# Mixer start-up: table loads moved to the ScalarE queue, weight loads reordered on SP, and the first image's token load brought forward

A Trainium2 kernel in raw Bass, reviewed for correctness before it was run.

## The reference

~~~python
import numpy as np
import jax
import jax.numpy as jnp
def _softmax(x, axis=-1):
    return jax.nn.softmax(x, axis=axis)
def _gelu(x):
    return jax.nn.gelu(x, approximate=True)
def _silu(x):
    return jax.nn.silu(x)
def _sigmoid(x):
    return jax.nn.sigmoid(x)
def _layernorm(x, axis=-1, eps=1e-5):
    m = jnp.mean(x, axis=axis, keepdims=True)
    v = jnp.var(x, axis=axis, keepdims=True)
    return (x - m) / jnp.sqrt(v + eps)
def _scatter_add(tgt, idx, src, axis=0):
    return tgt.at[idx].add(src)
def _segment_sum(src, seg, n):
    return jax.ops.segment_sum(src, seg, n)
kernel_name = 'mk_conv_attn_hybrid_d2_conv_nhwc96_eedcf0'
def setup_inputs(seed: int = 0):
    np.random.seed(seed)
    _w = jnp.asarray
    def _rec_inputs():
        import jax
        import jax.numpy as jnp
        _gk = jax.random.key(seed)
        x = -0.0003305 + 1 * jax.random.normal(jax.random.fold_in(_gk, 1), (64, 55, 55, 96), jnp.float32)
        return x
    x = _rec_inputs()
    def _L0_conv_setup():
        import jax, jax.numpy as jnp
        import numpy as np
        B, R, C, CH, N = (64, 55, 55, 96, 25)
        def _nonoverlap_mask(n):
            m = np.zeros((n, n), dtype=np.float32)
            idx = np.arange(0, n, 3)
            m[np.ix_(idx, idx)] = 1.0
            m[n // 2, n // 2] = 0.0
            return jnp.asarray(m)
        key = jax.random.key(seed)
        k1, k2, k3 = jax.random.split(key, 3)
        x = jax.random.normal(k1, (B, R, C, CH), dtype=jnp.float32)
        raw_kernel = jax.random.normal(k2, (CH, N, N), dtype=jnp.float32) * (1.0 / N)
        bias = jax.random.normal(k3, (CH,), dtype=jnp.float32) * 0.01
        return {'x': x, 'raw_kernel': raw_kernel, 'bias': bias}
    _L0_conv_all = _L0_conv_setup()
    _L0_conv_in = {k: v for k, v in _L0_conv_all.items() if k in ('raw_kernel', 'bias', )}
    del _L0_conv_all
    def _L1_attn_setup():
        import jax, jax.numpy as jnp
        import numpy as np
        B, N, C, H = (32, 4096, 96, 192)
        EPS = 1e-05
        def _bn(v, gamma, beta, mean, var):
            return (v - mean) * (gamma / jnp.sqrt(var + EPS)) + beta
        key = jax.random.key(seed)
        ks = jax.random.split(key, 8)
        s = 0.05
        return {'x': jax.random.normal(ks[0], (B, N, C), dtype=jnp.float32), 'w1': jax.random.normal(ks[1], (H, C), dtype=jnp.float32) * s, 'bn1_gamma': jnp.ones((H,), jnp.float32), 'bn1_beta': jnp.zeros((H,), jnp.float32), 'bn1_mean': jnp.zeros((H,), jnp.float32), 'bn1_var': jnp.ones((H,), jnp.float32), 'r': jax.random.normal(ks[2], (H, H), dtype=jnp.float32) * s, 'i': jax.random.normal(ks[3], (H, H), dtype=jnp.float32) * s, 'rb': jax.random.normal(ks[4], (H,), dtype=jnp.float32) * s, 'ib': jax.random.normal(ks[5], (H,), dtype=jnp.float32) * s, 'w2': jax.random.normal(ks[6], (C, H), dtype=jnp.float32) * s, 'bn2_gamma': jnp.ones((C,), jnp.float32), 'bn2_beta': jnp.zeros((C,), jnp.float32), 'bn2_mean': jnp.zeros((C,), jnp.float32), 'bn2_var': jnp.ones((C,), jnp.float32)}
    _L1_attn_all = _L1_attn_setup()
    _L1_attn_in = {k: v for k, v in _L1_attn_all.items() if k in ('w1', 'bn1_gamma', 'bn1_beta', 'bn1_mean', 'bn1_var', 'r', 'i', 'rb', 'ib', 'w2', 'bn2_gamma', 'bn2_beta', 'bn2_mean', 'bn2_var', )}
    del _L1_attn_all
    def _L1_ffn_setup():
        import jax, jax.numpy as jnp
        import numpy as np
        def _float_quantize(x, exp_bits, man_bits):
            bias = 2 ** (exp_bits - 1) - 1
            _, e = jnp.frexp(x)
            e = e - 1
            e = jnp.maximum(e, 1 - bias)
            scale = jnp.exp2((e - man_bits).astype(x.dtype))
            q = jnp.round(x / scale) * scale
            max_val = jnp.asarray((2.0 - 2.0 ** (-man_bits)) * 2.0 ** bias, x.dtype)
            q = jnp.where(jnp.abs(q) > max_val, jnp.sign(q) * jnp.inf, q)
            return jnp.where(x == 0, jnp.zeros_like(x), q)
        EXP_MUL, MAN_MUL = (5, 2)
        EXP_ACC, MAN_ACC = (5, 10)
        q_mul = lambda x: _float_quantize(x, EXP_MUL, MAN_MUL)
        q_acc = lambda x: _float_quantize(x, EXP_ACC, MAN_ACC)
        def _qlinear(x, W, b):
            y = q_acc(jnp.einsum('bsk,nk->bsn', q_mul(x), q_mul(W)))
            return q_acc(y + q_mul(b))
        key = jax.random.key(seed)
        ks = jax.random.split(key, 5)
        n_embd, hidden = (96, 4 * 96)
        B, S = (16, 4096)
        s_in = 1.0 / np.sqrt(n_embd)
        s_h = 1.0 / np.sqrt(hidden)
        return {'x': jax.random.normal(ks[0], (B, S, n_embd), jnp.float32), 'W1': jax.random.normal(ks[1], (hidden, n_embd), jnp.float32) * s_in, 'b1': jax.random.normal(ks[2], (hidden,), jnp.float32) * s_in, 'W2': jax.random.normal(ks[3], (n_embd, hidden), jnp.float32) * s_h, 'b2': jax.random.normal(ks[4], (n_embd,), jnp.float32) * s_h}
    _L1_ffn_all = _L1_ffn_setup()
    _L1_ffn_in = {k: v for k, v in _L1_ffn_all.items() if k in ('W1', 'b1', 'W2', 'b2', )}
    del _L1_ffn_all
    return {
        "x": x,
        "L0_conv_raw_kernel": _L0_conv_in["raw_kernel"],
        "L0_conv_bias": _L0_conv_in["bias"],
        "L1_attn_w1": _L1_attn_in["w1"],
        "L1_attn_bn1_gamma": _L1_attn_in["bn1_gamma"],
        "L1_attn_bn1_beta": _L1_attn_in["bn1_beta"],
        "L1_attn_bn1_mean": _L1_attn_in["bn1_mean"],
        "L1_attn_bn1_var": _L1_attn_in["bn1_var"],
        "L1_attn_r": _L1_attn_in["r"],
        "L1_attn_i": _L1_attn_in["i"],
        "L1_attn_rb": _L1_attn_in["rb"],
        "L1_attn_ib": _L1_attn_in["ib"],
        "L1_attn_w2": _L1_attn_in["w2"],
        "L1_attn_bn2_gamma": _L1_attn_in["bn2_gamma"],
        "L1_attn_bn2_beta": _L1_attn_in["bn2_beta"],
        "L1_attn_bn2_mean": _L1_attn_in["bn2_mean"],
        "L1_attn_bn2_var": _L1_attn_in["bn2_var"],
        "L1_ffn_W1": _L1_ffn_in["W1"],
        "L1_ffn_b1": _L1_ffn_in["b1"],
        "L1_ffn_W2": _L1_ffn_in["W2"],
        "L1_ffn_b2": _L1_ffn_in["b2"],
    }
def reference(x, L0_conv_raw_kernel, L0_conv_bias, L1_attn_w1, L1_attn_bn1_gamma, L1_attn_bn1_beta, L1_attn_bn1_mean, L1_attn_bn1_var, L1_attn_r, L1_attn_i, L1_attn_rb, L1_attn_ib, L1_attn_w2, L1_attn_bn2_gamma, L1_attn_bn2_beta, L1_attn_bn2_mean, L1_attn_bn2_var, L1_ffn_W1, L1_ffn_b1, L1_ffn_W2, L1_ffn_b2):
    import jax
    import jax.numpy as jnp
    def _L0_conv_ref(x, raw_kernel, bias):
        import jax, jax.numpy as jnp
        import numpy as np
        B, R, C, CH, N = (64, 55, 55, 96, 25)
        def _nonoverlap_mask(n):
            m = np.zeros((n, n), dtype=np.float32)
            idx = np.arange(0, n, 3)
            m[np.ix_(idx, idx)] = 1.0
            m[n // 2, n // 2] = 0.0
            return jnp.asarray(m)
        ch, n, _ = raw_kernel.shape
        kernel = raw_kernel * _nonoverlap_mask(n)
        k = kernel.transpose(1, 2, 0)[:, :, None, :]
        lat = jax.lax.conv_general_dilated(x, k, window_strides=(1, 1), padding='SAME', dimension_numbers=('NHWC', 'HWIO', 'NHWC'), feature_group_count=ch)
        out = lat * x + bias
        return out + x
    def _L1_attn_ref(x, w1, bn1_gamma, bn1_beta, bn1_mean, bn1_var, r, i, rb, ib, w2, bn2_gamma, bn2_beta, bn2_mean, bn2_var):
        import jax, jax.numpy as jnp
        import numpy as np
        B, N, C, H = (32, 4096, 96, 192)
        EPS = 1e-05
        def _bn(v, gamma, beta, mean, var):
            return (v - mean) * (gamma / jnp.sqrt(var + EPS)) + beta
        h = jnp.einsum('bnc,hc->bnh', x, w1)
        h = jax.nn.relu(_bn(h, bn1_gamma, bn1_beta, bn1_mean, bn1_var))
        X = jnp.fft.fft(h, axis=1, norm='ortho')
        rd = jnp.diagonal(r)
        idg = jnp.diagonal(i)
        xr = jax.nn.relu(X.real * rd - X.imag * idg + rb)
        xi = jax.nn.relu(X.imag * rd + X.real * idg + ib)
        y = jnp.fft.ifft(xr + 1j * xi, axis=1, norm='ortho').real.astype(jnp.float32)
        o = jnp.einsum('bnh,ch->bnc', y, w2)
        return _bn(o, bn2_gamma, bn2_beta, bn2_mean, bn2_var)
    def _L1_ffn_ref(x, W1, b1, W2, b2):
        import jax, jax.numpy as jnp
        import numpy as np
        def _float_quantize(x, exp_bits, man_bits):
            bias = 2 ** (exp_bits - 1) - 1
            _, e = jnp.frexp(x)
            e = e - 1
            e = jnp.maximum(e, 1 - bias)
            scale = jnp.exp2((e - man_bits).astype(x.dtype))
            q = jnp.round(x / scale) * scale
            max_val = jnp.asarray((2.0 - 2.0 ** (-man_bits)) * 2.0 ** bias, x.dtype)
            q = jnp.where(jnp.abs(q) > max_val, jnp.sign(q) * jnp.inf, q)
            return jnp.where(x == 0, jnp.zeros_like(x), q)
        EXP_MUL, MAN_MUL = (5, 2)
        EXP_ACC, MAN_ACC = (5, 10)
        q_mul = lambda x: _float_quantize(x, EXP_MUL, MAN_MUL)
        q_acc = lambda x: _float_quantize(x, EXP_ACC, MAN_ACC)
        def _qlinear(x, W, b):
            y = q_acc(jnp.einsum('bsk,nk->bsn', q_mul(x), q_mul(W)))
            return q_acc(y + q_mul(b))
        h = jax.nn.relu(_qlinear(x, W1, b1))
        y = _qlinear(h, W2, b2)
        return y
    def _gn(v, G=32, eps=1e-5):
        B_, H_, W_, C_ = v.shape
        g = v.reshape(B_, H_, W_, G, C_ // G)
        m = jnp.mean(g, axis=(1, 2, 4), keepdims=True)
        s = jnp.var(g, axis=(1, 2, 4), keepdims=True)
        return ((g - m) / jnp.sqrt(s + eps)).reshape(v.shape)
    def _ln_c(v, eps=1e-6):
        m = jnp.mean(v, axis=-1, keepdims=True)
        s = jnp.var(v, axis=-1, keepdims=True)
        return (v - m) / jnp.sqrt(s + eps)
    def _ln_t(v, eps=1e-5):
        m = jnp.mean(v, axis=-1, keepdims=True)
        s = jnp.var(v, axis=-1, keepdims=True)
        return (v - m) / jnp.sqrt(s + eps)
    def _to_tokens(v):
        B_, H_, W_, C_ = v.shape
        return v.reshape(B_, H_ * W_, C_)
    def _from_tokens(t, like):
        return t.reshape(like.shape)
    x = _L0_conv_ref(x, L0_conv_raw_kernel, L0_conv_bias)
    t = _to_tokens(x)
    t = t + _L1_attn_ref(_ln_t(t), L1_attn_w1, L1_attn_bn1_gamma, L1_attn_bn1_beta, L1_attn_bn1_mean, L1_attn_bn1_var, L1_attn_r, L1_attn_i, L1_attn_rb, L1_attn_ib, L1_attn_w2, L1_attn_bn2_gamma, L1_attn_bn2_beta, L1_attn_bn2_mean, L1_attn_bn2_var)
    t = t + _L1_ffn_ref(_ln_t(t), L1_ffn_W1, L1_ffn_b1, L1_ffn_W2, L1_ffn_b2)
    x = _from_tokens(t, x)
    return x
_drawn_inputs = setup_inputs
def setup_inputs(seed=0):
    import zlib
    import numpy as np
    out = dict(_drawn_inputs(seed))
    spreads = {'L1_attn_bn1_gamma': (1.0, 0.6),
     'L1_attn_bn1_beta': (0.0, 0.442),
     'L1_attn_bn1_mean': (0.0, 0.45),
     'L1_attn_bn1_var': (1.0, 0.6),
     'L1_attn_bn2_gamma': (1.0, 0.2),
     'L1_attn_bn2_beta': (0.0, 0.1),
     'L1_attn_bn2_mean': (0.0, 0.1),
     'L1_attn_bn2_var': (1.0, 0.2)}
    factors = {'L1_attn_i': 4.27, 'L1_attn_ib': 3.026}
    for name, (base, spread) in spreads.items():
        noise = np.random.default_rng([zlib.crc32(name.encode()), seed]).standard_normal(out[name].shape)
        drawn = base * np.exp(spread * noise) if base else spread * noise
        out[name] = jnp.asarray(drawn.astype(out[name].dtype))
    for name, factor in factors.items():
        out[name] = (out[name] * factor).astype(out[name].dtype)
    return out
~~~

## The kernel before

This version passed the check below.

Parts that the change does not touch are left out, as marked.

~~~python
from contextlib import ExitStack
import numpy as np
import concourse.bass as bass
from concourse import mybir
ALU = mybir.AluOpType
ACT = mybir.ActivationFunctionType
F32 = mybir.dt.float32
F16 = mybir.dt.float16
F8 = mybir.dt.float8e5
B = 64
R = 55
C = 96
H = 192
HH = H // 2
F = 384
FM = F // 128
RAWK = 25
KT = 9
DIL = 3
BN_EPS = 1e-5
LN_EPS = 1e-5
GR = 6
GC = 19
GP = GR * GC
HALO = KT // 2
TROWS = GR + GR + HALO
TW = TROWS * GC
CG = 3
NG = C // CG
RING = 5
BANKS = 8
TOEP_CH = 12
WIDTH = 96
UNITS = ([(1, 13 * n, min(13, B - 13 * n)) for n in range(5)]
# ... lines 35 to 71 left out
U = 121
S = 25
N = U * S
KH = U // 2 + 1
PAIRS_K = (KH + 1) // 2
SLOTS = PAIRS_K + 1
M = 4 * SLOTS
Q = 4 * S
NS = 8
CHUNKS = NS * B
CHUNK = (0, 4, 7, 10, 13, 16, 19, 22, 25)
MIXED = (0, 4, 8, 12, 16, 20, 24, 28, 31)
GROUP = (0, 8, 16, 24, 31)
PART = (0, 5, 10, 15, 20, 25)
JC = 4
KC = 8
TOK = JC * U
AR = 3
XR = 3
OR = 3
SCALE = -2
TURN = -1
GATE = 10
JOIN = 12
MIX = 14
INV = 15
ROWS = 29
RES = 30
NORM = 39
TURN2 = 40
UP = 41
DOWN = 42
FIRST = -9
LAST = CHUNKS + DOWN + 1
# ... lines 106 to 141 left out
def conv_stage(nc, xh, bands, cb, x1):
    with ExitStack() as ctx:
        def sb(name, shape, dt=F32):
            return ctx.enter_context(nc.sbuf_tensor(name, shape, dt))
        def sem(name):
            return ctx.enter_context(nc.semaphore(name))
# ... lines 148 to 151 left out
        ps = [ctx.enter_context(nc.psum_tensor(f"cps{s}", [128, 512], F32)) for s in range(BANKS)]
# ... lines 153 to 170 left out
        @block.sync
        def _(sp):
            for u, unit in enumerate(UNITS):
                size = size_of(unit)
                for g in range(NG):
                    n = u * NG + g
                    if n >= RING:
                        sp.wait_ge(gated, n - RING + 1)
                    at = offsets[u] + g * 128 * size
                    sp.dma_start(xin[n % RING][:, 0:size],
                                 xh[at:at + 128 * size].rearrange("(p n) -> p n", p=128)).then_inc(x_in[n % RING], 16)
        @block.scalar
        def _(act):
            act.dma_start(cbias[:, :], cb.rearrange("(a c) -> a c", a=1).broadcast_to([128, C])).then_inc(cb_in, 16)
            for k in range(C // TOEP_CH):
                act.dma_start(toep[:, k * TOEP_CH:(k + 1) * TOEP_CH, :],
                              bands[:, k * TOEP_CH:(k + 1) * TOEP_CH, :]).then_inc(toep_in[k], 16)
            for u, unit in enumerate(UNITS):
                yr, b0, ni = unit
                act.wait_ge(biased, (u + 1) * NG)
                o = xout[u % 2][:, 0:columns_of(unit), :].rearrange("p (q b x) c -> p q b (x c)", b=ni, x=DIL)
                for q in range(blocks_of(yr)):
                    for r in rows_of(unit, q):
                        y = DIL * (q * GR + r) + yr
                        dst = x1[b0:b0 + ni, y, 0:DIL * (GC - 1), :].rearrange("b (j x) c -> j b (x c)", x=DIL)
                        act.dma_start(dst, o[r * GC:r * GC + GC - 1, q, :, :]).then_inc(x_out[u % 2], 16)
                    nr = len(rows_of(unit, q))
                    y0 = DIL * q * GR + yr
                    dst = x1[b0:b0 + ni, y0:y0 + DIL * (nr - 1) + 1:DIL, R - 1, :].rearrange("b r c -> r b c")
                    act.dma_start(dst, o[GC - 1:GC - 1 + GC * (nr - 1) + 1:GC, q, :, 0:C]).then_inc(x_out[u % 2], 16)
            for s in range(2):
                act.wait_ge(x_out[s], 16 * stored_before(len(UNITS) + (len(UNITS) + s) % 2))
        @block.vector
        def _(dve):
            def add_bias(n):
# ... lines 206 to 208 left out
                zs = xout[u % 2][0:GP, 0:cols, g * CG:(g + 1) * CG]
                cbg = cbias[0:GP, g * CG:(g + 1) * CG].unsqueeze(1).broadcast_to([GP, cols, CG])
                nc.vector.tensor_tensor(zs, zs, cbg, ALU.add).then_inc(biased, 1)
            dve.wait_ge(cb_in, 16)
# ... lines 213 to 228 left out
        def _(pe):
            for u, unit in enumerate(UNITS):
# ... lines 231 to 233 left out
                for g in range(NG):
                    n = u * NG + g
                    if u == 0 and g % (TOEP_CH // CG) == 0:
                        pe.wait_ge(toep_in[g * CG // TOEP_CH], 16)
                    pe.wait_ge(x_in[n % RING], 16 * (n // RING + 1))
# ... lines 239 to 252 left out
def mixer_stage(nc, x1, p, a_d, g_d, out):
    with ExitStack() as ctx:
        def sb(name, shape, dt=F32):
            return ctx.enter_context(nc.sbuf_tensor(name, shape, dt))
        def sem(name):
            return ctx.enter_context(nc.semaphore(name))
        fa = sb("fa", [U, M])
        fb = sb("fb", [Q, PAIRS_K, Q])
        ib = sb("ib", [Q, PAIRS_K, Q])
        ia = sb("ia", [M, U])
        ident = sb("ident", [128, 128])
        w1t = sb("w1t", [C + 1, H])
        w2t = sb("w2t", [HH + 1, 2, C])
# ... lines 266 to 270 left out
        w1q = sb("w1q", [C, F], F8)
        w2q = sb("w2q", [128, FM, C], F8)
        b1q = sb("b1q", [128, FM])
        b2q = sb("b2q", [U, C], F16)
        tok = [sb(f"tok{s}", [U, S, C + 1]) for s in range(2)]
        xnt = [sb(f"xnt{s}", [C + 1, JC, U]) for s in range(2)]
        hid = [sb(f"hid{s}", [U, 2, H]) for s in range(2)]
        arow = [sb(f"arow{s}", [M, JC, H]) for s in range(AR)]
        acol = sb("acol", [Q, PAIRS_K, H])
        spec = sb("spec", [HH + 1, 2, PAIRS_K, Q])
        gc = [sb(f"gc{s}", [HH, KC, Q // 2]) for s in range(2)]
        gq = [sb(f"gq{s}", [HH, KC, Q // 2]) for s in range(2)]
        gv = [sb(f"gv{s}", [HH, KC, Q // 2]) for s in range(2)]
        mixed = sb("mixed", [Q, SLOTS, C])
        grow = sb("grow", [M, S, C])
        t_res = sb("t_res", [U, S, C])
        t2 = [sb(f"t2{s}", [U, S, C]) for s in range(2)]
        xn2 = [sb(f"xn2{s}", [U, JC, C]) for s in range(2)]
        xq = [sb(f"xq{s}", [C, TOK], F8) for s in range(XR)]
        y16 = [sb(f"y16{s}", [128, FM, TOK], F16) for s in range(2)]
        hq = [sb(f"hq{s}", [128, FM, TOK], F8) for s in range(2)]
        z16 = [sb(f"z16{s}", [U, JC, C], F16) for s in range(2)]
        o_sb = [sb(f"o_sb{s}", [U, JC, C]) for s in range(OR)]
        bn = sb("bn", [U, 2 * S, 6])
        mean2 = [sb(f"mean{s}", [U, 2 * S]) for s in range(2)]
        rstd = [sb(f"rstd{s}", [U, 2 * S]) for s in range(2)]
        diff = sb("diff", [U, 2 * S])
        var = sb("var", [U, 2 * S])
        sq = sb("sq", [U, 2 * S])
        ps = ctx.enter_context(nc.psum_tensor("ps", [128, 8, 512], F32))
        with ExitStack() as wctx:
            def wsem(name):
                return wctx.enter_context(nc.semaphore(name))
            w1n = t_res[0:HH, 0:2, :]
            w2n = t_res[0:C, 2:4, :].rearrange("p a b -> p (a b)")
            stage = wctx.enter_context(nc.sbuf_tensor("stage", [128, 700], F32))
            m1 = stage[0:128, 0:FM * C].rearrange("p (m c) -> p m c", m=FM)
            b1n = stage[0:128, 288:288 + FM]
            gam1 = stage[0:HH, 292:294]
            var1 = stage[0:HH, 294:296]
            gam2 = stage[0:C, 296:297]
            var2 = stage[0:C, 297:298]
            b8 = wctx.enter_context(nc.sbuf_tensor("b8", [128, C + 4], F8))
            m2 = t_res[0:C, 4:8, :].rearrange("p a b -> p (a b)")
            b2n = t_res[0:U, 8, :]
            rows = [spec[C:C + 1, 1, 2 * n:2 * n + 2, 0:C] for n in range(4)]
            rows2 = [spec[C:C + 1, 1, 8 + n, 0:C] for n in range(4)]
            newton = [[stage[0:HH, 300 + 2 * n:302 + 2 * n] for n in range(2)],
                      [stage[0:C, 304 + n:305 + n] for n in range(2)],
                      [spec[C:C + 1, 1, 12 + 2 * n:14 + 2 * n, 0:C] for n in range(2)],
                      [spec[C:C + 1, 1, 16 + n, 0:C] for n in range(2)]]
            w_in = wsem("w_in")
            w_var = wsem("w_var")
            w_root = wsem("w_root")
            w_step = wsem("w_step")
            w_scaled = wsem("w_scaled")
            w_turned = wsem("w_turned")
            w_set = wsem("w_set")
            LOADS = 30
            block = wctx.enter_context(nc.Block())
            @block.sync
            def _(sp):
                def ld(dst, src):
                    sp.dma_start(dst, src, allow_slow_non_contiguous=True).then_inc(w_in, 16)
                ld(fa[:, :], p["c_fa"])
                ld(fb[:, :, :], p["c_fb"])
                ld(ib[:, :, :], p["c_ib"])
                ld(ia[:, :], p["c_ia"])
                ld(ident[:, :], p["c_id"])
                ld(w1n, p["w1"].rearrange("(a p) c -> p a c", a=2))
                ld(w2n, p["w2"])
                ld(m1, p["W1"].rearrange("(m p) c -> p m c", m=FM))
                ld(m2, p["W2"])
                ld(b1n, p["b1"].rearrange("(m p) -> p m", m=FM))
                ld(b2n, p["b2"].rearrange("(a c) -> a c", a=1).broadcast_to([U, C]))
                ld(gam1, p["g1"].rearrange("(a p) -> p a", a=2))
                ld(var1, p["v1"].rearrange("(a p) -> p a", a=2))
                ld(gam2, p["g2"].rearrange("(p a) -> p a", a=1))
                ld(var2, p["v2"].rearrange("(p a) -> p a", a=1))
                for n, k in enumerate(("g1", "be1", "me1", "v1")):
                    ld(rows[n], p[k].rearrange("(o a c) -> o a c", o=1, a=2))
                for n, k in enumerate(("g2", "be2", "me2", "v2")):
                    ld(rows2[n], p[k].rearrange("(o c) -> o c", o=1))
                ld(rb[:, :], p["rb"].rearrange("(a p) -> p a", a=2))
                ld(ibias[:, :], p["ib"].rearrange("(a p) -> p a", a=2))
                for dst, k in ((rd, "r"), (idg, "i")):
                    flat = p[k].rearrange("a b -> (a b)")
                    for a in range(2):
                        at = a * HH * (H + 1)
                        ld(dst[:, a:a + 1],
                           flat[at:at + (HH - 1) * (H + 1) + 1:H + 1].rearrange("(p o) -> p o", o=1))
                sp.wait_ge(w_in, 16 * (LOADS - 1))
            @block.vector
            def _(dve):
                steps = [0]
                def then(ins):
                    steps[0] += 1
                    ins.then_inc(w_step, 1)
                    dve.wait_ge(w_step, steps[0])
                dve.wait_ge(w_in, 16 * (LOADS - 1))
                last = None
                for v, n in zip((var1, var2, rows[3], rows2[3]), newton):
                    nc.vector.tensor_scalar(n[0], v, BN_EPS, None, ALU.add)
                nc.vector.tensor_scalar(nrd[:, :], rd[:, :], -1.0, None, ALU.mult).then_inc(w_var, 1)
                dve.wait_ge(w_root, 1)
                for v, n in zip((var1, var2, rows[3], rows2[3]), newton):
                    last = nc.vector.reciprocal(v, n[1])
                then(last)
                for v, n in zip((var1, var2, rows[3], rows2[3]), newton):
                    last = nc.vector.tensor_tensor(n[1], v, v, ALU.mult)
                then(last)
                for v, n in zip((var1, var2, rows[3], rows2[3]), newton):
                    last = nc.vector.tensor_tensor(n[1], n[1], n[0], ALU.mult)
# ... lines 384 to 394 left out
                for a in range(2):
                    nc.vector.tensor_scalar(w1n[:, a, :], w1n[:, a, :], gam1[:, a:a + 1], None, ALU.mult)
                then(nc.vector.tensor_scalar(w2n, w2n, gam2, None, ALU.mult))
                then(nc.vector.tensor_reduce(gam1, w1n, mybir.AxisListType.X, ALU.add))
                then(nc.vector.tensor_scalar(gam1, gam1, 1.0 / C, None, ALU.mult))
                for a in range(2):
                    last = nc.vector.tensor_scalar(w1n[:, a, :], w1n[:, a, :], gam1[:, a:a + 1], None,
                                                   ALU.subtract)
                last.then_inc(w_scaled, 1)
# ... lines 404 to 407 left out
                then(nc.vector.tensor_tensor(rows2[1], rows2[1], rows2[2], ALU.subtract))
                nc.vector.tensor_scalar(w2t[C:C + 1, 0, :], rows2[1], 2.0 * R, None, ALU.mult)
                nc.vector.tensor_copy(b8[:, 0:FM], b1n, saturate=False)
                then(nc.vector.tensor_copy(b8[0:U, 4:4 + C], b2n, saturate=False))
                nc.vector.tensor_copy(b1q[:, :], b8[:, 0:FM])
                then(nc.vector.tensor_copy(b2q[:, :], b8[0:U, 4:4 + C]))
                dve.wait_ge(w_turned, 1)
                nc.vector.tensor_copy(w1t[0:C, :], ps[0:C, 0, 0:H])
                nc.vector.tensor_copy(w2t[0:HH, :, :].rearrange("p a c -> p (a c)"), ps[0:HH, 1, 0:2 * C])
                nc.vector.tensor_copy(w1q[:, :], ps[0:C, 2, 0:F], saturate=False)
                nc.vector.tensor_copy(w2q[:, :, :].rearrange("p m c -> p (m c)"), ps[:, 3, 0:FM * C],
                                      saturate=False)
                nc.vector.memset(mixed[:, PAIRS_K, :], 0.0)
                for v in tok:
                    nc.vector.memset(v[:, :, C:C + 1], 1.0)
                for v in y16:
                    nc.vector.memset(v[:, :, :], 0.0)
                then(nc.vector.memset(spec[HH:HH + 1, :, :, :], 0.0))
                nc.vector.memset(spec[HH:HH + 1, 0, 0, 0:1], 1.0)
            @block.scalar
            def _(act):
                act.wait_ge(w_var, 1)
                for n in newton:
                    last = nc.scalar.activation(n[1], n[0], ACT.Sqrt)
                last.then_inc(w_root, 1)
            @block.tensor
            def _(pe):
                pe.wait_ge(w_in, 16 * (LOADS - 1))
                pe.wait_ge(w_scaled, 1)
                for a in range(2):
                    nc.tensor.transpose(ps[0:C, 0, a * HH:(a + 1) * HH], w1n[:, a, :], ident[0:HH, 0:HH])
                    nc.tensor.transpose(ps[0:HH, 1, a * C:(a + 1) * C], w2n[:, a * HH:(a + 1) * HH],
                                        ident[0:C, 0:C])
                for m in range(FM):
                    nc.tensor.transpose(ps[0:C, 2, m * 128:(m + 1) * 128], m1[:, m, :], ident[:, :])
                    last = nc.tensor.transpose(ps[:, 3, m * C:(m + 1) * C], m2[:, m * 128:(m + 1) * 128],
                                               ident[0:C, 0:C])
                last.then_inc(w_turned, 1)
        tok_in = [sem(f"tok_in{s}") for s in range(2)]
        tok_scaled = sem("tok_scaled")
        turned = sem("turned")
        xnt_ready = sem("xnt_ready")
        w1_done = sem("w1_done")
        hid_ready = sem("hid_ready")
        a_done = sem("a_done")
        a_ready = [sem(f"a_ready{h}") for h in range(2)]
        a_stored = [sem(f"a_stored{s}") for s in range(AR)]
        acol_in = [sem(f"acol_in{q}") for q in range(4)]
        x_done = sem("x_done")
        c_ready = sem("c_ready")
        m_ready = sem("m_ready")
        v_ready = sem("v_ready")
        v_cut = sem("v_cut")
        s_ready = sem("s_ready")
        d_ready = sem("d_ready")
        w2_done = sem("w2_done")
        w2_ready = sem("w2_ready")
        i_done = sem("i_done")
        g_ready = sem("g_ready")
        g_stored = [sem(f"g_stored{q}") for q in range(4)]
        grow_in = [sem(f"grow_in{h}") for h in range(2)]
        res_in = [sem(f"res_in{h}") for h in range(2)]
        ia_done = sem("ia_done")
        t2_ready = sem("t2_ready")
        xn2_ready = sem("xn2_ready")
        turned2 = sem("turned2")
        xq_ready = sem("xq_ready")
        f1_done = sem("f1_done")
        y16_ready = sem("y16_ready")
        relu_ready = sem("relu_ready")
        hq_ready = sem("hq_ready")
        f2_done = sem("f2_done")
        z_ready = sem("z_ready")
        z_biased = sem("z_biased")
        o_ready = sem("o_ready")
        o_stored = [sem(f"o_stored{s}") for s in range(OR)]
        root_ready = sem("root_ready")
        scale_ready = sem("scale_ready")
        ln_step = sem("ln_step")
        tok_stats = sem("tok_stats")
        t2_stats = sem("t2_stats")
        x1s = x1.rearrange("b y x c -> b (y x) c").rearrange("b (u s) c -> b u s c", u=U)
        outs = out.rearrange("b y x c -> b (y x) c").rearrange("b (u s) c -> b u s c", u=U)
        COL = ps[0:HH, 0:2, :].rearrange("p n (k t) -> p (n k) t", t=128)
        TURNED, WIDE, ROW, MIXP, INVP, DOWNP = 2, 3, 4, 5, 6, 7
        def group(t):
            q = t % NS // 2
            return GROUP[q], GROUP[q + 1], GROUP[q + 1] - GROUP[q], t % 2
        def mixed_before(t):
            return max(0, (t // NS - 1) * NS + t % NS // 2 * 2 + 2)
        def rounds(k):
            return 0 if k < B else S, 2 * S if 0 <= k - 5 < B else S
        def uses(n, s, r):
            return len(range(s, n + 1, r))
        LN_STEPS = 9
        SLOTS_G = range(FIRST, LAST + 1)
        block = ctx.enter_context(nc.Block())
        @block.sync
        def _(sp):
            def store_rows(n):
                i, (c0, c1) = n // NS, tokens(n)
                for h in range(2):
                    sp.wait_ge(a_ready[h], n + 1)
                sp.dma_start(a_d[i, c0:c1, :, :].rearrange("s m h -> m s h"),
                             arow[n % AR][:, 0:c1 - c0, :]).then_inc(a_stored[n % AR], 16)
            def load_columns(i, q):
                for s in range(AR):
                    sp.wait_ge(a_stored[s], 16 * uses(i * NS + NS - 1, s, AR))
                if i:
                    sp.wait_ge(x_done, (i - 1) * NS + 2 * q + 2)
                src = a_d[i].rearrange("s (r p) h -> (s r) p h", p=SLOTS)
                sp.dma_start(acol[:, GROUP[q]:GROUP[q + 1], :],
                             src[:, GROUP[q]:GROUP[q + 1], :]).then_inc(acol_in[q], 16)
            def store_mixed(n):
                i, q = n // NS, n % NS // 2
                sp.wait_ge(g_ready, n + 1)
                p0, p1 = GROUP[q], GROUP[q + 1] if q < 3 else SLOTS
                sp.dma_start(g_d[i].rearrange("s (r p) c -> (s r) p c", p=SLOTS)[:, p0:p1, :],
                             mixed[:, p0:p1, :]).then_inc(g_stored[q], 16)
            def load_back(i, h):
                c0, c1 = CHUNK[4 * h], CHUNK[4 * h + 4]
                for q in range(4):
                    sp.wait_ge(g_stored[q], 16 * (i + 1))
                if i:
                    sp.wait_ge(ia_done, (i - 1) * NS + 4 * h + 4)
                for m0 in (0, M // 2):
                    sp.dma_start(grow[m0:m0 + M // 2, c0:c1, :],
                                 g_d[i, c0:c1].rearrange("s m c -> m s c")[m0:m0 + M // 2]).then_inc(grow_in[h], 16)
                if i:
                    sp.wait_ge(t2_ready, (i - 1) * NS + 4 * h + 4)
                sp.dma_start(t_res[:, c0:c1, :], x1s[i, :, c0:c1, :]).then_inc(res_in[h], 16)
            def load_tokens(k):
                if k >= 2:
                    sp.wait_ge(turned, (k - 1) * NS)
                sp.dma_start(tok[k % 2][:, :, 0:C], x1s[k]).then_inc(tok_in[k % 2], 16)
            def store_out(n):
                i, (c0, c1) = n // NS, tokens(n)
                sp.wait_ge(o_ready, n + 1)
                sp.dma_start(outs[i, :, c0:c1, :], o_sb[n % OR][:, 0:c1 - c0, :]).then_inc(o_stored[n % OR], 16)
            for g in SLOTS_G:
                if g % NS == 7 and 0 <= g // NS + 2 < B:
                    load_tokens(g // NS + 2)
                if here(g - 1):
                    store_rows(g - 1)
                if g % NS == 0 and 0 <= g // NS - 1 < B:
                    for q in range(3):
                        load_columns(g // NS - 1, q)
                if g % NS == 2 and 0 <= g // NS - 1 < B:
                    load_columns(g // NS - 1, 3)
                if here(g - INV - 1) and (g - INV - 1) % 2:
                    store_mixed(g - INV - 1)
                if g % NS == 1 and 0 <= g // NS - 3 < B:
                    load_back(g // NS - 3, 0)
                if g % NS == 5 and 0 <= g // NS - 3 < B:
                    load_back(g // NS - 3, 1)
                if here(g - DOWN - 1):
                    store_out(g - DOWN - 1)
            for s in range(OR):
                sp.wait_ge(o_stored[s], 16 * uses(CHUNKS - 1, s, OR))
        @block.gpsimd
        def _(pool):
            b2 = b2q[:, :].unsqueeze(1).broadcast_to([U, JC, C])
            def cut_value(t):
                pool.wait_ge(v_ready, t + 1)
# ... lines 572 to 578 left out
            def finish(n):
                c0, c1 = tokens(n)
                z = z16[n % 2][:, 0:c1 - c0, :]
                pool.wait_ge(z_ready, n + 1)
                nc.gpsimd.tensor_tensor(z, z, b2[:, 0:c1 - c0, :], ALU.add).then_inc(z_biased, 1)
                pool.wait_ge(z_biased, n + 1)
                if n >= OR:
# ... lines 586 to 588 left out
            def scale(n):
                k, (c0, c1) = n // NS, tokens(n)
                pool.wait_ge(scale_ready, k + 1)
                v = tok[k % 2][:, c0:c1, 0:C]
                nc.gpsimd.tensor_tensor(v, v, rstd[k % 2][:, c0:c1].unsqueeze(2).broadcast_to([U, c1 - c0, C]),
                                        ALU.mult).then_inc(tok_scaled, 1)
            for g in SLOTS_G:
# ... lines 596 to 604 left out
        @block.scalar
        def _(act):
            def out_turn2(n):
                w = tokens(n)[1] - tokens(n)[0]
                act.wait_ge(turned2, n + 1)
                if n >= XR:
                    act.wait_ge(f1_done, n - XR + 1)
                nc.scalar.activation(xq[n % XR][:, 0:w * U].rearrange("p (j t) -> p j t", t=U),
                                     ps[0:C, TURNED, :].rearrange("p (j t) -> p j t", j=JC)[:, 0:w, 0:U],
                                     ACT.Copy, saturate=False).then_inc(xq_ready, 1)
            def gate_value(t):
                n, hf = group(t)[2:]
                act.wait_ge(x_done, t + 1)
                if t >= 2:
                    act.wait_ge(v_ready, t - 1)
                nc.scalar.activation(gq[t % 2][:, 0:n, :], COL[:, 0:n, 0:Q // 2], ACT.Identity,
                                     bias=ibias[:, hf:hf + 1], scale=idg[:, hf:hf + 1])
            def gate_sum(t):
# ... lines 623 to 625 left out
                if mixed_before(t):
                    act.wait_ge(w2_done, mixed_before(t))
                nc.scalar.activation(sv, xi, ACT.Abs, scale=idg[:, hf:hf + 1])
                if t >= 2:
                    act.wait_ge(s_ready, t - 1)
                nc.scalar.activation(gc[t % 2][:, 0:n, :], xr, ACT.Identity, bias=rb[:, hf:hf + 1],
                                     scale=rd[:, hf:hf + 1])
                nc.scalar.activation(xr, xr, ACT.Abs, bias=rb[:, hf:hf + 1],
                                     scale=rd[:, hf:hf + 1]).then_inc(c_ready, 1)
            def relu(n, part):
                s0, s1 = halves(n)[part]
                act.wait_ge(w1_done, 2 * n + part + 1)
                if n:
                    act.wait_ge(a_done, 2 * n - 1 + part)
                nc.scalar.activation(hid[part][:, 0:s1 - s0, :].rearrange("p j h -> p (j h)"),
                                     ps[0:U, WIDE, 0:(s1 - s0) * H], ACT.Relu).then_inc(hid_ready, 1)
            def out_mix(n):
                p0, p1 = pairs_of(n)
                act.wait_ge(w2_done, n + 1)
                if n >= NS:
                    act.wait_ge(g_stored[n % NS // 2], 16 * (n // NS))
                nc.scalar.activation(mixed[:, p0:p1, :].rearrange("p k c -> p (k c)"),
                                     ps[0:Q, MIXP, 0:(p1 - p0) * C], ACT.Copy).then_inc(w2_ready, 1)
            def out_inverse(n):
                p0, p1 = pairs_of(n)
                act.wait_ge(i_done, n + 1)
                nc.scalar.activation(mixed[:, p0:p1, :].rearrange("p k c -> p (k c)"),
                                     ps[0:Q, INVP, 0:(p1 - p0) * C], ACT.Copy).then_inc(g_ready, 1)
            def out_down(n):
                w = tokens(n)[1] - tokens(n)[0]
                act.wait_ge(f2_done, n + 1)
                if n >= 2:
                    act.wait_ge(o_ready, n - 1)
                nc.scalar.activation(z16[n % 2][:, 0:w, :].rearrange("p j c -> p (j c)"),
                                     ps[0:U, DOWNP, 0:w * C], ACT.Copy).then_inc(z_ready, 1)
            def out_turn(n):
                w = tokens(n)[1] - tokens(n)[0]
                act.wait_ge(turned, n + 1)
                if n >= 2:
                    act.wait_ge(w1_done, 2 * n - 2)
                nc.scalar.activation(xnt[n % 2][:, 0:w, :],
                                     ps[0:C + 1, TURNED, :].rearrange("p (j t) -> p j t", j=JC)[:, 0:w, 0:U],
                                     ACT.Copy).then_inc(xnt_ready, 1)
            def out_up(n):
                w = (tokens(n)[1] - tokens(n)[0]) * U
                act.wait_ge(f1_done, n + 1)
                if n >= 2:
                    act.wait_ge(hq_ready, n - 1)
                nc.scalar.activation(y16[n % 2][:, :, 0:w], ps[:, MIXP:MIXP + FM, 0:w],
                                     ACT.Copy).then_inc(y16_ready, 1)
            def root(k):
                r0, r1 = rounds(k)
                act.wait_ge(ln_step, k * LN_STEPS + 4)
                nc.scalar.activation(rstd[k % 2][:, r0:r1], sq[:, r0:r1], ACT.Sqrt).then_inc(root_ready, 1)
            def rows_out(n, part):
                s0, s1 = halves(n)[part]
                c0 = tokens(n)[0]
                act.wait_ge(a_done, 2 * n + part + 1)
                if part == 0 and n >= AR:
                    act.wait_ge(a_stored[n % AR], 16 * (n // AR))
                nc.scalar.activation(arow[n % AR][:, s0 - c0:s1 - c0, :].rearrange("p j h -> p (j h)"),
                                     ps[0:M, ROW, 0:(s1 - s0) * H], ACT.Copy).then_inc(a_ready[part], 1)
# ... lines 688 to 715 left out
        def _(dve):
# ... lines 717 to 789 left out
            def token_stats(k, n):
                dve.wait_ge(tok_in[k % 2], 16 * (k // 2 + 1))
                for j in range(PART[n], PART[n + 1]):
                    last = nc.vector.bn_stats(bn[:, j, :], tok[k % 2][:, j, 0:C])
# ... lines 794 to 832 left out
        def _(pe):
            def columns(t):
# ... lines 835 to 839 left out
                for p in range(n):
                    last = nc.tensor.matmul(COL[:, p, 0:Q], acol[:, p0 + p, hf * HH:(hf + 1) * HH],
                                            fb[:, p0 + p, :], start=True, stop=True)
                last.then_inc(x_done, 1)
            def widen(n, part):
# ... lines 845 to 854 left out
            def rows(n, part):
# ... lines 856 to 861 left out
                elif n:
                    pe.wait_ge(a_ready[1], n)
                nc.tensor.matmul(ps[0:M, ROW, 0:(s1 - s0) * H], fa[:, :],
                                 hid[part][:, 0:s1 - s0, :].rearrange("p j h -> p (j h)"),
                                 start=True, stop=True).then_inc(a_done, 1)
# ... lines 867 to 880 left out
            def inverse(n):
# ... lines 882 to 887 left out
                for p in range(p0, p1):
                    last = nc.tensor.matmul(ps[0:Q, INVP, (p - p0) * C:(p - p0 + 1) * C], ib[:, p, :],
                                            mixed[:, p, :], start=True, stop=True)
                last.then_inc(i_done, 1)
            def down(n):
# ... lines 893 to 897 left out
                for j in range(w):
                    for m in range(FM):
                        last = nc.tensor.matmul(ps[0:U, DOWNP, C * j:C * (j + 1)],
                                                hq[n % 2][:, m, j * U:(j + 1) * U], w2q[:, m, :],
                                                start=(m == 0), stop=(m == FM - 1))
                last.then_inc(f2_done, 1)
            def turn(n):
# ... lines 905 to 910 left out
                for j in range(c0, c1):
                    last = nc.tensor.transpose(ps[0:C + 1, TURNED, 128 * (j - c0):128 * (j - c0) + U],
                                               tok[n // NS % 2][:, j, :], ident[0:U, 0:U])
                last.then_inc(turned, 1)
            def up(n):
# ... lines 916 to 919 left out
                if n:
                    pe.wait_ge(z_ready, n)
                    pe.wait_ge(y16_ready, n)
                for m in range(FM):
                    last = nc.tensor.matmul(ps[:, MIXP + m, 0:w], w1q[:, m * 128:(m + 1) * 128],
                                            xq[n % XR][:, 0:w], start=True, stop=True)
                last.then_inc(f1_done, 1)
            def inverse_rows(n):
                c0, c1 = tokens(n)
                pe.wait_ge(grow_in[n % NS // 4], 32 * (n // NS + 1))
                pe.wait_ge(a_ready[0], min(n + ROWS + 1, CHUNKS))
                pe.wait_ge(a_ready[1], min(n + ROWS, CHUNKS))
                if n:
                    pe.wait_ge(t2_ready, n)
                nc.tensor.matmul(ps[0:U, ROW, 0:(c1 - c0) * C], ia[:, :],
                                 grow[:, c0:c1, :].rearrange("p j c -> p (j c)"),
                                 start=True, stop=True).then_inc(ia_done, 1)
            def turn2(n):
                c0, c1 = tokens(n)
                pe.wait_ge(xn2_ready, n + 1)
                pe.wait_ge(xnt_ready, upto(n + TURN2 - TURN + 1))
                if n:
                    pe.wait_ge(xq_ready, n)
                for j in range(c1 - c0):
                    last = nc.tensor.transpose(ps[0:C, TURNED, 128 * j:128 * j + U], xn2[n % 2][:, j, :],
                                               ident[0:U, 0:U])
                last.then_inc(turned2, 1)
            for g in SLOTS_G:
                if here(g - GATE):
                    columns(g - GATE)
                if here(g - 1):
                    rows(g - 1, 1)
                if here(g):
                    widen(g, 0)
                if here(g - MIX):
                    mix(g - MIX)
                if here(g):
                    rows(g, 0)
                if here(g - INV):
                    inverse(g - INV)
                if here(g - DOWN):
                    down(g - DOWN)
                if here(g - TURN):
                    turn(g - TURN)
                if here(g):
                    widen(g, 1)
                if here(g - ROWS):
                    inverse_rows(g - ROWS)
                if here(g - UP):
# ... lines 969 to 971 left out
_INS = {
    "L0_conv_bias": "cb", "L1_attn_w1": "w1",
    "L1_attn_bn1_gamma": "g1", "L1_attn_bn1_beta": "be1", "L1_attn_bn1_mean": "me1", "L1_attn_bn1_var": "v1",
    "L1_attn_r": "r", "L1_attn_i": "i", "L1_attn_rb": "rb", "L1_attn_ib": "ib", "L1_attn_w2": "w2",
    "L1_attn_bn2_gamma": "g2", "L1_attn_bn2_beta": "be2", "L1_attn_bn2_mean": "me2", "L1_attn_bn2_var": "v2",
    "L1_ffn_W1": "W1", "L1_ffn_b1": "b1", "L1_ffn_W2": "W2", "L1_ffn_b2": "b2",
}
def build(nc, p, out):
    x1 = nc.dram_tensor("x1_d", [B, R, R, C], F32).ap()
    a_d = nc.dram_tensor("a_d", [B, S, M, H], F32).ap()
    g_d = nc.dram_tensor("g_d", [B, S, M, C], F32).ap()
    conv_stage(nc, p["x"], p["bands"], p["cb"], x1)
    mixer_stage(nc, x1, p, a_d, g_d, out)
def kernel(**inputs):
    import concourse.bacc as _bacc
# ... lines 987 to 989 left out
    for name, a in (("x", conv_input(np.asarray(inputs["x"]))),
                    ("bands", conv_bands(np.asarray(inputs["L0_conv_raw_kernel"])))):
        arrays[f"in_{name}"] = a
        p[name] = nc.dram_tensor(f"in_{name}", a.shape, F32, kind="ExternalInput").ap()
    for name, short in _INS.items():
        a = np.ascontiguousarray(inputs[name])
        arrays[f"in_{name}"] = a
        p[short] = nc.dram_tensor(f"in_{name}", a.shape, mybir.dt.from_np(a.dtype), kind="ExternalInput").ap()
    for name, a in transform_constants().items():
        arrays[f"in_{name}"] = a
        p[name] = nc.dram_tensor(f"in_{name}", a.shape, F32, kind="ExternalInput").ap()
    out = nc.dram_tensor("out_0", (B, R, R, C), F32, kind="ExternalOutput").ap()
# ... lines 1002 to 1005 left out
~~~

## The change

The mixer's set-up phase is meant to start useful work sooner. The four large transform tables go out on the ScalarE DMA queue under their own semaphore `tables_in`, which only TensorE waits for, just before its main loop. On SP the small normalisation vectors are loaded first and the weight matrices after them. The load of image 0's tokens follows at the end of the set-up block, so that it overlaps the weight preparation.

~~~diff
--- before.py
+++ after.py
@@ -297,8 +297,11 @@
         diff = sb("diff", [U, 2 * S])
         var = sb("var", [U, 2 * S])
         sq = sb("sq", [U, 2 * S])
         ps = ctx.enter_context(nc.psum_tensor("ps", [128, 8, 512], F32))
+        x1s = x1.rearrange("b y x c -> b (y x) c").rearrange("b (u s) c -> b u s c", u=U)
+        tok_in = [sem(f"tok_in{s}") for s in range(2)]
+        tables_in = sem("tables_in")
         with ExitStack() as wctx:
             def wsem(name):
                 return wctx.enter_context(nc.semaphore(name))
             w1n = t_res[0:HH, 0:2, :]
@@ -325,25 +328,14 @@
             w_step = wsem("w_step")
             w_scaled = wsem("w_scaled")
             w_turned = wsem("w_turned")
             w_set = wsem("w_set")
-            LOADS = 30
+            LOADS = 25
             block = wctx.enter_context(nc.Block())
             @block.sync
             def _(sp):
                 def ld(dst, src):
                     sp.dma_start(dst, src, allow_slow_non_contiguous=True).then_inc(w_in, 16)
-                ld(fa[:, :], p["c_fa"])
-                ld(fb[:, :, :], p["c_fb"])
-                ld(ib[:, :, :], p["c_ib"])
-                ld(ia[:, :], p["c_ia"])
-                ld(ident[:, :], p["c_id"])
-                ld(w1n, p["w1"].rearrange("(a p) c -> p a c", a=2))
-                ld(w2n, p["w2"])
-                ld(m1, p["W1"].rearrange("(m p) c -> p m c", m=FM))
-                ld(m2, p["W2"])
-                ld(b1n, p["b1"].rearrange("(m p) -> p m", m=FM))
-                ld(b2n, p["b2"].rearrange("(a c) -> a c", a=1).broadcast_to([U, C]))
                 ld(gam1, p["g1"].rearrange("(a p) -> p a", a=2))
                 ld(var1, p["v1"].rearrange("(a p) -> p a", a=2))
                 ld(gam2, p["g2"].rearrange("(p a) -> p a", a=1))
                 ld(var2, p["v2"].rearrange("(p a) -> p a", a=1))
@@ -358,8 +350,16 @@
                     for a in range(2):
                         at = a * HH * (H + 1)
                         ld(dst[:, a:a + 1],
                            flat[at:at + (HH - 1) * (H + 1) + 1:H + 1].rearrange("(p o) -> p o", o=1))
+                ld(ident[:, :], p["c_id"])
+                ld(w1n, p["w1"].rearrange("(a p) c -> p a c", a=2))
+                ld(w2n, p["w2"])
+                ld(m1, p["W1"].rearrange("(m p) c -> p m c", m=FM))
+                ld(m2, p["W2"])
+                ld(b1n, p["b1"].rearrange("(m p) -> p m", m=FM))
+                ld(b2n, p["b2"].rearrange("(a c) -> a c", a=1).broadcast_to([U, C]))
+                sp.dma_start(tok[0][:, :, 0:C], x1s[0]).then_inc(tok_in[0], 16)
                 sp.wait_ge(w_in, 16 * (LOADS - 1))
             @block.vector
             def _(dve):
                 steps = [0]
@@ -425,8 +425,10 @@
                 then(nc.vector.memset(spec[HH:HH + 1, :, :, :], 0.0))
                 nc.vector.memset(spec[HH:HH + 1, 0, 0, 0:1], 1.0)
             @block.scalar
             def _(act):
+                for dst, k in ((fa[:, :], "c_fa"), (fb[:, :, :], "c_fb"), (ib[:, :, :], "c_ib"), (ia[:, :], "c_ia")):
+                    act.dma_start(dst, p[k]).then_inc(tables_in, 16)
                 act.wait_ge(w_var, 1)
                 for n in newton:
                     last = nc.scalar.activation(n[1], n[0], ACT.Sqrt)
                 last.then_inc(w_root, 1)
@@ -442,9 +444,8 @@
                     nc.tensor.transpose(ps[0:C, 2, m * 128:(m + 1) * 128], m1[:, m, :], ident[:, :])
                     last = nc.tensor.transpose(ps[:, 3, m * C:(m + 1) * C], m2[:, m * 128:(m + 1) * 128],
                                                ident[0:C, 0:C])
                 last.then_inc(w_turned, 1)
-        tok_in = [sem(f"tok_in{s}") for s in range(2)]
         tok_scaled = sem("tok_scaled")
         turned = sem("turned")
         xnt_ready = sem("xnt_ready")
         w1_done = sem("w1_done")
@@ -485,9 +486,8 @@
         scale_ready = sem("scale_ready")
         ln_step = sem("ln_step")
         tok_stats = sem("tok_stats")
         t2_stats = sem("t2_stats")
-        x1s = x1.rearrange("b y x c -> b (y x) c").rearrange("b (u s) c -> b u s c", u=U)
         outs = out.rearrange("b y x c -> b (y x) c").rearrange("b (u s) c -> b u s c", u=U)
         COL = ps[0:HH, 0:2, :].rearrange("p n (k t) -> p (n k) t", t=128)
         TURNED, WIDE, ROW, MIXP, INVP, DOWNP = 2, 3, 4, 5, 6, 7
         def group(t):
@@ -544,9 +544,9 @@
                 i, (c0, c1) = n // NS, tokens(n)
                 sp.wait_ge(o_ready, n + 1)
                 sp.dma_start(outs[i, :, c0:c1, :], o_sb[n % OR][:, 0:c1 - c0, :]).then_inc(o_stored[n % OR], 16)
             for g in SLOTS_G:
-                if g % NS == 7 and 0 <= g // NS + 2 < B:
+                if g % NS == 7 and 1 <= g // NS + 2 < B:
                     load_tokens(g // NS + 2)
                 if here(g - 1):
                     store_rows(g - 1)
                 if g % NS == 0 and 0 <= g // NS - 1 < B:
@@ -943,8 +943,9 @@
                 for j in range(c1 - c0):
                     last = nc.tensor.transpose(ps[0:C, TURNED, 128 * j:128 * j + U], xn2[n % 2][:, j, :],
                                                ident[0:U, 0:U])
                 last.then_inc(turned2, 1)
+            pe.wait_ge(tables_in, 64)
             for g in SLOTS_G:
                 if here(g - GATE):
                     columns(g - GATE)
                 if here(g - 1):
~~~

## The check

The check is the build for the chip, then a run in the instruction-level simulator with its race detector on. The run must end, and the outputs must be finite and agree with the reference within bounds. The ways it can end:

A. it passes
B. a data race: two accesses to the same memory (SBUF, PSUM or DRAM) that nothing orders, a PSUM bank conflict among them
C. a semaphore race: a wait that different increments can meet, or an increment or clear that is not ordered with a wait and can change what the wait sees
D. deadlock or hang: instructions wait on each other for ever, whether the build finds the cycle, the simulator stops, or the run times out
E. NaN or inf turns up in an output or on the way
F. wrong values: finite, but they differ from the reference by more than the check allows
G. a read of memory that was never written or still holds another tile's data, or an access out of bounds
H. the build refuses the kernel: no space, an operand or instruction that the hardware rules do not allow, or a check of the builder such as low-precision accumulation
I. the chip stops the program with an error

## The review, before the run

**Highest risk: the count on `w_in`.** Every `ld` adds 16 to `w_in`. The three set-up waits, on SP, VectorE and TensorE, are all for `16 * (LOADS - 1)`.

Loads before the change:
- Tables and `ident`: 5.
- `w1n`, `w2n`, `m1`, `m2`, `b1n`, `b2n`: 6.
- `gam1`, `var1`, `gam2`, `var2`: 4.
- `rows`: 4, and `rows2`: 4.
- `rb`, `ibias`: 2.
- `rd` and `idg`, two columns each: 4.

That makes 29. `LOADS = 30` gave a wait for 464 = 16 * 29, which is every load.

The change takes out `fa`, `fb`, `ib` and `ia`. `ident` is only moved. The loads left are 4 + 4 + 4 + 2 + 4 + 7 = 25, worth 400. The tok[0] load goes to `tok_in[0]` and adds nothing here. `LOADS = 25` makes the wait 16 * 24 = 384, one whole DMA short; the matching value is 26.

The old wait needed every increment, so completion order did not matter. The new one can be met by any 24 of 25 loads, or by a mixture of partial completions. The Trainium skill's page "DMA: Bandwidth & Descriptors" says that DMAs from one issuing engine do not complete in FIFO order. It also says that a shared count does not tell which bytes have landed. Issue order on SP therefore does not rescue it.

The load left out may be `b2n`, issued last and read by `tensor_copy(b8[0:U, 4:4 + C], b2n, ...)`. It may equally be `m2`, read by the transposes, or one of the 96-element diagonal gathers into `rd` and `idg`. No other wait covers `b2n`, `m2` or `rd` before its first read. SP's own wait is short too, so the last increment of `w_in` is also unordered with the end of `wctx`, where that semaphore is released.

The race can be reported at the ambiguous wait or at the unordered read of a late buffer. The wait comes first in time. `b2n` is read only after the Newton steps and weight scaling, so its bytes would probably have landed and the values may well be right.

**`tables_in`.** Four DMAs of 16 give 64, and `pe.wait_ge(tables_in, 64)` needs all of them. In the code shown, the readers of `fa`, `fb`, `ib` and `ia` are matmuls after that wait. Safe.

**Missing `allow_slow_non_contiguous` on the ScalarE loads.** The tables are whole DRAM tensors copied into whole SBUF tensors, contiguous per partition. Safe.

**tok[0] load.** The old trip was g = -9 (-9 % 8 = 7, -9 // 8 + 2 = 0). The new bound `1 <= g // NS + 2` drops exactly that trip, and g = -1 still loads k = 1. `tok_in[0]` gets one 16 for k = 0, as `16 * (k // 2 + 1)` in `token_stats` expects. k = 2 still waits for `turned >= 8`. Safe.

**tok[0] DMA against the VectorE memset.** The DMA writes channels 0:C, while `memset(v[:, :, C:C + 1], 1.0)` writes channel C. The bytes are disjoint though interleaved. Safe if the detector compares exact patterns.

**x1 read earlier.** ScalarE waits for all `x_out` stores before the conv block ends. The mixer block begins after that, and SBUF reuse already depended on the same boundary. Safe.

**Deadlock.** The wait for 384 is below the 400 available. ScalarE issues its DMAs without waiting, then takes `w_var`. No new cycle.

**Space, PSUM, numerics.** One more semaphore; no new SBUF or PSUM use; arithmetic unchanged.

The place that deserves the least trust is `LOADS = 25` with its three waits. A partial wait on a semaphore shared by 25 unordered DMAs is a semaphore race in its plainest form. The unordered read of `b2n` or another late load is the second reading of the same fault.

Chances: A 4%, B 20%, C 70%, D 1%, E 1%, F 1%, G 2%, H 1%, I 0%.

Forecast: C

## The result

The version failed with a semaphore race.

~~~text
SemaphoreRace: SP (I-9292) waits for semaphore $122 w_in >= 384, which can be met by SP (I-9165) (incremented it to 16), SP (I-9166) (incremented it to 32), SP (I-9167) (incremented it to 48), SP (I-9168) (incremented it to 64), SP (I-9169) (incremented it to 80), SP (I-9170) (incremented it to 96), SP (I-9171) (incremented it to 112), SP (I-9172) (incremented it to 128), SP (I-9173) (incremented it to 144), SP (I-9174) (incremented it to 160), SP (I-9175) (incremented it to 176), SP (I-9176) (incremented it to 192), SP (I-9177) (incremented it to 208), SP (I-9178) (incremented it to 224), SP (I-9179) (incremented it to 240), SP (I-9180) (incremented it to 256), SP (I-9181) (incremented it to 272), SP (I-9182) (incremented it to 288), SP (I-9183) (incremented it to 304), SP (I-9184) (incremented it to 320), SP (I-9185) (incremented it to 336), SP (I-9186) (incremented it to 352), SP (I-9187) (incremented it to 368), SP (I-9188) (incremented it to 384) and also by SP (I-9166) (incremented it to 32), SP (I-9167) (incremented it to 48), SP (I-9168) (incremented it to 64), SP (I-9169) (incremented it to 80), SP (I-9170) (incremented it to 96), SP (I-9171) (incremented it to 112), SP (I-9172) (incremented it to 128), SP (I-9173) (incremented it to 144), SP (I-9174) (incremented it to  [cut]
~~~

## The repair

A later version passed the same check. Against the failing version:

~~~diff
--- before.py
+++ after.py
@@ -323,19 +323,19 @@
                       [spec[C:C + 1, 1, 12 + 2 * n:14 + 2 * n, 0:C] for n in range(2)],
                       [spec[C:C + 1, 1, 16 + n, 0:C] for n in range(2)]]
             w_in = wsem("w_in")
             w_var = wsem("w_var")
             w_root = wsem("w_root")
             w_step = wsem("w_step")
             w_scaled = wsem("w_scaled")
             w_turned = wsem("w_turned")
             w_set = wsem("w_set")
-            LOADS = 25
+            LOADS = 26
             block = wctx.enter_context(nc.Block())
             @block.sync
             def _(sp):
                 def ld(dst, src):
                     sp.dma_start(dst, src, allow_slow_non_contiguous=True).then_inc(w_in, 16)
                 ld(gam1, p["g1"].rearrange("(a p) -> p a", a=2))
                 ld(var1, p["v1"].rearrange("(a p) -> p a", a=2))
                 ld(gam2, p["g2"].rearrange("(p a) -> p a", a=1))
                 ld(var2, p["v2"].rearrange("(p a) -> p a", a=1))
~~~

## Why

The fault is the pair of `LOADS = 25` and the waits that use it as `16 * (LOADS - 1)`.

Each call of `ld` adds 16 to `w_in`. After the change SP makes these calls:
- `gam1`, `var1`, `gam2`, `var2`: 4.
- the `rows` loop: 4.
- the `rows2` loop: 4.
- `rb` and `ibias`: 2.
- the diagonal gathers into `rd` and `idg`, two columns each: 4.
- `ident`, `w1n`, `w2n`, `m1`, `m2`, `b1n`, `b2n`: 7.

That is 25 loads, worth 400. The new load of `tok[0]` counts on `tok_in[0]`, and the four tables count on `tables_in`, so neither adds to `w_in`.

The waits ask for 16 * 24 = 384. Before the change there were 29 loads and `LOADS = 30`, so the waits asked for 464 = 16 * 29, which is every increment. The constant has to be one more than the number of loads. Four loads left the semaphore, since `ident` was only moved, but the constant went down by five.

The message shows this directly. It names SP (I-9292) waiting for `w_in >= 384`. The first set that can meet the wait runs from I-9165 to I-9188, which is 24 instructions that bring the count from 16 to 384. The second set starts at I-9166 and leaves I-9165 out. To reach 384 without I-9165 takes one further increment of 16, which agrees with the 25 loads counted above. The printed text is cut before that entry.

Once one load more than the wait needs exists, a passed wait no longer says which loads are complete. VectorE and TensorE use the same threshold. VectorE reads `b1n`, `b2n`, `rd` and the normalisation vectors after it, and TensorE reads `ident`, `m1` and `m2` after it. For the buffers that only these waits protect, any of the loads could still be in flight.

The repair is one line, `LOADS = 26`. All three waits become 16 * 25 = 400, the whole sum of the increments. Only one set of increments can reach that number, so the ambiguity is gone and every load has landed before a reader passes. This cures the fault and does not merely silence the check.

The repair leaves the rest of the change as it was, and the repaired version passed. These parts therefore needed no change for the check to pass: the tables on the ScalarE queue, `pe.wait_ge(tables_in, 64)`, the early load of `tok[0]`, the bound `1 <= g // NS + 2 < B`, the new order of the loads, and the earlier definitions of `x1s` and `tok_in`.

The evidence does not settle whether a data race on a late buffer would have been reported next, nor whether the output values would have been wrong. No run shows the failing version going past this message.

## On a chip

Yes, it could do harm: the wait can pass while one or more loads have not fully landed, and VectorE or TensorE may then read old bytes, for example in `b2n` or `m2`. This rests on the Trainium skill's page "DMA: Bandwidth & Descriptors", which says that completion is not FIFO per issuing engine and reports stale reads on trn2 when DMAs in flight shared one semaphore. How often it would strike this kernel is not shown.

## The review in hindsight

The review named the fault and chose the right letter. The deciding step was to list every `ld` on both sides of the change and compare the totals with the waits: 29 loads against 464 before, 25 loads against 384 after. Counting the moved `ident` as still present was what separated 26 from 25.

It also tested the old constant first, which showed that `LOADS` had to be one more than the number of loads. Without that step, `LOADS = 25` beside 25 loads could have looked correct.

It closed the possible escape through issue order by the completion rule for DMAs, and it weighed a data-race report against a semaphore-race report by noting that "The wait comes first in time". The tool reported the wait on SP, one of the three waits listed. The other parts judged safe, among them `tables_in` and the `tok[0]` load, stayed unchanged in the version that passed.

## What to carry to other kernels

When loads are added to, removed from or moved off a shared semaphore, count the remaining increments again and compare the sum with every wait on it, including any offset such as `LOADS - 1`. A load that is deleted in one place and added in another on the same semaphore has not left the count. A wait that stands for a whole batch of DMAs must equal the full sum, because a smaller number can be met by different sets of them and does not say which data has landed.
